# A change to a kernel

A Trainium2 kernel in Tile for eight cores. Each change is traced through the code before it is run; then its result is given, and at the end why.

## The inputs

From the reference program:

~~~python
kernel_name = 'mk_sandwich_d1_jaxref_r8_7ac624'
~~~

The reference program's inputs, by name, type and shape, before any split over the cores:

~~~text
L0_attn_hidden_states: bfloat16 [4, 256, 512]
L0_attn_Wq: bfloat16 [4096, 512]
L0_attn_Wk_down: bfloat16 [256, 512]
L0_attn_Wv_down: bfloat16 [256, 512]
L0_attn_Wk_up: bfloat16 [1024, 256]
L0_attn_Wv_up: bfloat16 [1024, 256]
L0_attn_Wo: bfloat16 [512, 4096]
L0_ffn_gate_w: bfloat16 [16, 512]
L0_ffn_w_gate_up: bfloat16 [16, 256, 512]
L0_ffn_w_down: bfloat16 [16, 512, 128]
L0_ffn_shared_w_gate_up: bfloat16 [1024, 512]
L0_ffn_shared_w_down: bfloat16 [512, 512]
~~~

## The kernel

This version passes the check below.

~~~python
from contextlib import ExitStack
from concourse import mybir
import concourse.bass as bass
from concourse.masks import make_identity
from concourse.libnrt import PhysicalAddress, get_dma_mask_from_physical, logical_to_physical_core_id
BF = mybir.dt.bfloat16
F32 = mybir.dt.float32
ALU = mybir.AluOpType
ACTF = mybir.ActivationFunctionType
AX = mybir.AxisListType
PLAN = """
Qm01 gf Km0 Qe01/a ge/v Qm00 Ke0/v S011 Qe00/a Vm1 R011/v Km1 E011/a Ve1/v S000 Qm10 R000/v Ke1/a E000/a S010
Qe10/v Vm0 Qm11 R010/v E010/a Ve0/v S110 Qm30 C00/v R110/v N000/p Qe11/a E110/a C01/v S100 N011/v N010/p Qm20
R100/v Qe30/a E100/a T000 Qe20/v T011 S310 Qm21 X011/v R310/v X000/a Qm31 C10/v E310/a N100/v Qe21/v T100
Qe31/a O00 X100/v S200 Y00/a S300 R200/v O10 T010 E200/a W00 R300/v S210 X010/v Y10/a S311 C20/v R210/v O01
N200/p E300/a W10 R311/v Y01/v T200 E311/a S111 C30/v X200/v W01 N300/p R111/v E210/a C31/v O20 N310/v T300
S211 N311/v Y20/a X300/v T310 E111/a R211/v T311 O30 W20 Y30/v X310/a E211/a C11/v N110/v W30 N111/v X311/a
C21/v N211/v T111 send0/a xch0 T110 N210/v O31 X111/a X110/v T210 Y31/a T211 X210/v O11 X211/a za0 Y11/a z0
O21 L10/v W11 Y21/a L20/v p10/p W21 m10/p L30/v x10/v p20/p W31 hn0/v hf0 send1/a xch1 he0/v za1 lg0 fix0/p
U00 le0/v g10/v th0/a z1 tab/a g20/v U04 L11/v Bm00 sl00/a U02 Be00/a L21/v p11/p sl04/a M00/v m11/p U01 L31/v
sl02/a A00/v p21/p x11/v Bm01 sl01/a U03 Be01/a A04/v M01/p hn1/v M02/v fix1/p hf1 sl03/a A01/v he1/v A02/v
lg1 U14 le1/v g11/v th1/a U10 M03/p g21/v sl14/a pick/p A03/v Bm10 sl10/a A14/v U13 Be10/a M10/v U11 A10/v
sl13/a Dp0 sl11/a Dp4 M11/v A11/v Bm11 U12 Be11/v M13/v Dp1 A13/v sl12/a Do1 M12/v A12/v Dp3 Dp2 Do3 send2/a
xch2 Do0 Do2 Do4 z2
"""
EPS = 1e-5
SCALE = 1.0 / (128.0 ** 0.5)
ALL8 = [list(range(8))]
def input_shard_spec():
    return {
        "L0_attn_hidden_states": (("core_a", "core_b"), None, None),
        "L0_attn_Wq": ("hbm", None),
        "L0_attn_Wk_up": ("hbm", None),
        "L0_attn_Wv_up": ("hbm", None),
        "L0_attn_Wo": (None, "hbm"),
        "L0_ffn_w_gate_up": ("hbm", None, None),
        "L0_ffn_w_down": ("hbm", None, None),
        "L0_ffn_shared_w_down": (None, "hbm"),
    }
def phys_of(arm, rank):
    return logical_to_physical_core_id(arm.logical - arm.logical % 8 + rank, arm.node_id_4)
def n_engines(arm, src, dst):
    return bin(get_dma_mask_from_physical(phys_of(arm, src) % 128, phys_of(arm, dst))).count("1")
def route(arm, dst_rank):
    phys = phys_of(arm, dst_rank)
    pa = PhysicalAddress.from_phys(phys, node_id=arm.node_id_4)
    return dict(pid=pa.pnc, routing_id=pa.rid, dma_engine_mask=get_dma_mask_from_physical(int(arm) % 128, phys))
def kernel(tc, ins, outs):
    nc = tc.nc
    x = ins["L0_attn_hidden_states"]
    wq, wkd, wvd = ins["L0_attn_Wq"], ins["L0_attn_Wk_down"], ins["L0_attn_Wv_down"]
    wku, wvu, wo = ins["L0_attn_Wk_up"], ins["L0_attn_Wv_up"], ins["L0_attn_Wo"]
    gw, wgu, wdn = ins["L0_ffn_gate_w"], ins["L0_ffn_w_gate_up"], ins["L0_ffn_w_down"]
    sgu, sdn = ins["L0_ffn_shared_w_gate_up"], ins["L0_ffn_shared_w_down"]
    out = outs[0]
    with tc.sbuf_pool(name="const", bufs=1) as cp, tc.sbuf_pool(name="wts", bufs=1) as wp, \
            tc.sbuf_pool(name="act", bufs=1) as ap, tc.sbuf_pool(name="work", bufs=3) as kp, ExitStack() as stack:
        x_sb = [ap.tile([128, 512], BF, name=f"x_sb{c}") for c in range(2)]
        nc.sync.dma_start(out=x_sb[0][:], in_=x[0, 0:128, :])
        nc.sync.dma_start(out=x_sb[1][:], in_=x[0, 128:256, :])
        gw_nat = wp.tile([16, 512], BF, name="gw_nat")
        nc.gpsimd.dma_start(out=gw_nat[:], in_=gw[:, :])
        own = nc.sync.partition_id() % 2
        wkdT = wp.tile([128, 4, 256], BF, name="wkdT")
        wvdT = wp.tile([128, 4, 256], BF, name="wvdT")
        nc.sync.dma_start_transpose(out=wkdT[:], in_=wkd[:, :])
        nc.sync.dma_start_transpose(out=wvdT[:], in_=wvd[:, :])
        wkuT = wp.tile([128, 2, 512], BF, name="wkuT")
        wvuT = wp.tile([128, 2, 512], BF, name="wvuT")
        wq01 = [wp.tile([128, 4, 512], BF, name=f"wqT{g}") for g in range(2)]
        wq23 = wp.tile([128, 4, 1024], BF, name="wqT23")
        wo_2 = [wp.tile([128, 8, 512], BF, name=f"woT{g}") for g in range(2)]
        wqT = [wq01[0][:], wq01[1][:], wq23[:, :, 0:512], wq23[:, :, 512:1024]]
        woT = [wo_2[g // 2][:, (g % 2) * 4:(g % 2) * 4 + 4, :] for g in range(4)]
        nc.sync.dma_start_transpose(out=wq01[0][:], in_=wq[0:512, :])
        nc.sync.dma_start_transpose(out=wkuT[:], in_=wku[:, :])
        nc.sync.dma_start_transpose(out=wvuT[:], in_=wvu[:, :])
        nc.sync.dma_start_transpose(out=wq01[1][:], in_=wq[512:1024, :])
        nc.sync.dma_start_transpose(out=wq23[:], in_=wq[1024:2048, :])
        for g in range(2):
            nc.sync.dma_start_transpose(out=wo_2[g][:], in_=wo[:, g * 1024:(g + 1) * 1024])
        gwT = wp.tile([128, 4, 16], BF, name="gwT")
        sguT = wp.tile([128, 4, 512], BF, name="sguT")
        sdnT = wp.tile([128, 2, 512], BF, name="sdnT")
        wgu_f = wgu.rearrange("e i h -> (e i) h")
        wdn_f = wdn.rearrange("e h i -> (e h) i")
        wguT = [wp.tile([128, 4, 1024], BF, name=f"wguT{n}") for n in range(2)]
        wdnT = [wp.tile([128, 1, 2048], BF, name=f"wdnT{n}") for n in range(2)]
        def load_gu(n, part=None):
            lo, hi = (0, 1024) if part is None else (part * 512, part * 512 + 512)
            nc.sync.dma_start_transpose(out=wguT[n][:, :, lo:hi], in_=wgu_f[n * 1024 + lo:n * 1024 + hi, :])
        def load_dn(n):
            nc.sync.dma_start_transpose(out=wdnT[n][:], in_=wdn_f[n * 2048:(n + 1) * 2048, :])
        def load_gs():
            for n in range(2):
                nc.sync.dma_start_transpose(out=sguT[:, :, n * 256:(n + 1) * 256], in_=sgu[bass.ds(own * 256 + n * 512, 256), :])
        def load_sdn():
            nc.sync.dma_start_transpose(out=sdnT[:], in_=sdn[:, :])
        load_gu(0)
        load_gu(1, 0)
        ident = cp.tile([128, 128], BF, name="ident")
        make_identity(nc, ident[:])
        mask = cp.tile([128, 256], F32, name="mask")
        nc.gpsimd.memset(mask[:], 0.0)
        nc.gpsimd.affine_select(out=mask[:, 128:256], in_=mask[:, 128:256], compare_op=ALU.is_ge, fill=-1e9,
                                base=0, pattern=[[-1, 128]], channel_multiplier=1)
        iota16 = cp.tile([128, 16], F32, name="iota16")
        nc.gpsimd.iota(out=iota16[:], pattern=[[1, 16]], base=0, channel_multiplier=0,
                       allow_small_or_imprecise_dtypes=True)
        pm = cp.tile([128, 2], F32, name="pm")
        nc.gpsimd.memset(pm[:, 0:1], 0.5)
        nc.gpsimd.memset(pm[:, 1:2], -0.5)
        mhalf = cp.tile([128, 1], F32, name="mhalf")
        nc.gpsimd.memset(mhalf[:], -0.5)
        gid = nc.gpsimd.partition_id() % 2
        gath = [ap.tile([128, 8, 256], BF, name=f"gath{c}") for c in range(2)]
        for c in range(2):
            nc.gpsimd.memset(gath[c][:], 0.0)
        epsb = cp.tile([128, 1], F32, name="epsb")
        nc.vector.memset(epsb[:], EPS)
        zeros = cp.tile([128, 512], BF, name="zeros")
        nc.vector.memset(zeros[:], 0.0)
        scr = cp.tile([128, 3], F32, name="scr")
        rank = cp.tile([128, 2], BF, name="rank")
        nc.scalar.activation(out=scr[:, 2:3], in_=epsb[:], func=ACTF.Sqrt)
        vid = nc.vector.partition_id() % 2
        nc.vector.tensor_copy(out=rank[:, 0:1], in_=zeros[:, bass.ds(vid, 1)])
        ET = mybir.EngineType
        order = {ET.PE, ET.DVE, ET.Activation, ET.Pool}
        pp = stack.enter_context(tc.psum_pool(name="ps", bufs=1))
        ms = ExitStack()
        ms.enter_context(tc.manual_schedule(engines=order))
        def bank(c, name):
            return pp.tile([128, 512], F32, name=name, tag=f"y{c}")
        y = [bank(c, f"y{c}") for c in range(2)]
        def wide(name, dt=F32):
            return pp.tile([128, 512], dt, name=name, tag="mm", bufs=4)
        def warm(n):
            wps = wide("wps")
            for _ in range(n):
                nc.tensor.matmul(wps[:], lhsT=zeros[:, 0:128], rhs=zeros[:], start=True, stop=True)
        warm(8)
        st = kp.tile([128, 2, 6], F32, name="x_st")
        mv = kp.tile([128, 2, 2], F32, name="x_mv")
        sd = [kp.tile([128, 1], F32, name="x_sd", bufs=2) for c in range(2)]
        rs = [kp.tile([128, 1], F32, name="x_rs", bufs=2) for c in range(2)]
        xn = [kp.tile([128, 512], BF, name="xn", bufs=2) for c in range(2)]
        xT = ap.tile([128, 4, 256], BF, name="xT")
        def x_stats(c):
            nc.vector.bn_aggr(out=mv[:, c, :], in_=st[:, c, :])
            nc.scalar.activation(out=sd[c][:], in_=mv[:, c, 1:2], func=ACTF.Sqrt, bias=epsb[:])
        def x_norm(c):
            if c:
                nc.vector.reciprocal(out=rs[c][:], in_=sd[c][:])
            nc.vector.tensor_scalar(out=xn[c][:], in0=x_sb[c][:], scalar1=mv[:, c, 0:1], scalar2=rs[c][:],
                                    op0=ALU.subtract, op1=ALU.mult)
        def x_flip(c):
            tp = pp.tile([128, 4, 128], BF, name="tp", tag="mm", bufs=4)
            for k in range(4):
                nc.tensor.transpose(tp[:, k, :], xn[c][:, k * 128:(k + 1) * 128], ident[:])
            eng = nc.vector.tensor_copy if c else nc.scalar.copy
            eng(out=xT[:, :, c * 128:(c + 1) * 128], in_=tp[:])
        nc.vector.bn_stats(out=st[:, 0, :], in_=x_sb[0][:])
        x_stats(0)
        nc.vector.bn_stats(out=st[:, 1, :], in_=x_sb[1][:])
        nc.vector.reciprocal(out=rs[0][:], in_=sd[0][:])
        x_stats(1)
        x_norm(0)
        x_flip(0)
        x_norm(1)
        x_flip(1)
        warm(2)
        nc.scalar.activation(out=scr[:, 0:1], in_=epsb[:], func=ACTF.Exp)
        mxs = ap.tile([128, 2], F32, name="mxs")
        vxe = ap.tile([128, 2], F32, name="vxe")
        xc = [ap.tile([128, 512], F32, name=f"xc{c}") for c in range(2)]
        nc.gpsimd.tensor_copy(out=mxs[:], in_=mv[:, :, 0])
        nc.gpsimd.tensor_scalar(out=vxe[:], in0=mv[:, :, 1], scalar1=EPS, scalar2=None, op0=ALU.add)
        for c in range(2):
            nc.gpsimd.tensor_scalar(out=xc[c][:], in0=x_sb[c][:], scalar1=mxs[:, c:c + 1], scalar2=None, op0=ALU.subtract)
        iota8 = cp.tile([128, 8], F32, name="iota8")
        nc.gpsimd.tensor_copy(out=iota8[:], in_=iota16[:, bass.ds(gid * 8, 8)])
        cmpT = ap.tile([128, 4, 8, 32], BF, name="cmpT")
        xTv = xT[:].rearrange("p k (m jh jp) -> p k jp jh m", jh=4, jp=2)
        for half in range(2):
            lat = pp.tile([128, 4, 4, 32], F32, name="lat", tag="mm", bufs=4)
            for hq in range(4):
                hk = half * 4 + hq
                for k in range(4):
                    for q in range(4):
                        jp, w = q // 2, q % 2
                        wd = wvdT if w else wkdT
                        nc.tensor.matmul(lat[q * 32:(q + 1) * 32, :, hq, :],
                                         lhsT=wd[:, k, hk * 32:(hk + 1) * 32],
                                         rhs=xTv[:, k, jp], start=(k == 0), stop=(k == 3),
                                         tile_position=(0, q * 32))
            eng = nc.scalar.copy if half else nc.vector.tensor_copy
            eng(out=cmpT[:, :, half * 4:half * 4 + 4, :], in_=lat[:])
        kT = ap.tile([128, 4, 256], BF, name="kT")
        v_sb = ap.tile([128, 2, 512], BF, name="v_sb")
        got = [ap.tile([128, 512], BF, name=f"got{c}") for c in range(3)]
        y_sb = [ap.tile([128, 512], BF, name=f"y_sb{c}") for c in range(3)]
        x1 = ap.tile([128, 2, 512], F32, name="x1")
        x1o = ap.tile([128, 512], F32, name="x1o")
        zx = ap.tile([128, 512], F32, name="zx")
        hn = [ap.tile([128, 512], BF, name=f"hn{c}") for c in range(2)]
        hT = [ap.tile([128, 4, 128], BF, name=f"hT{c}") for c in range(2)]
        mixB = [ap.tile([128, 8, 128], BF, name=f"mixB{c}") for c in range(2)]
        aT = [ap.tile([128, 2, 2, 128], BF, name=f"aT{q}") for q in range(5)]
        t = {}
        n_down = [0]
        def small(name, n=1, dt=F32):
            return kp.tile([128, n], dt, name=name, bufs=2)
        def move(e, out, in_):
            (nc.scalar.copy if e == "a" else nc.vector.tensor_copy)(out=out, in_=in_)
        def ps(tag, shape, dt=F32):
            return pp.tile(shape, dt, name="ps_" + tag, tag=tag, bufs=4 if tag == "mm" else 2)
        def gf(e):
            t["gw"] = ps("s", [128, 4, 16], BF)
            for k in range(4):
                nc.tensor.transpose(t["gw"][:, k, :], gw_nat[:, k * 128:(k + 1) * 128], ident[0:16, 0:16])
        def ge(e):
            nc.vector.tensor_copy(out=gwT[:], in_=t["gw"][:])
        def Km(e, hp):
            p = t["K", hp] = ps("mm", [128, 2, 256])
            for i in range(2):
                h = hp * 2 + i
                for c in range(2):
                    nc.tensor.matmul(p[:, i, :], lhsT=wkuT[:, c, h * 128:(h + 1) * 128],
                                     rhs=cmpT[:, c].rearrange("p a b -> p (a b)"), start=(c == 0), stop=(c == 1))
        def Ke(e, hp):
            move(e, kT[:, hp * 2:hp * 2 + 2, :], t["K", hp][:])
        def Vm(e, s):
            p = t["V", s] = ps("mm", [128, 512])
            for c in range(2):
                nc.tensor.matmul(p[:], lhsT=cmpT[:, 2 + c, s * 4:s * 4 + 4, :].rearrange("p a b -> p (a b)"),
                                 rhs=wvuT[:, c, :], start=(c == 0), stop=(c == 1))
        def Ve(e, s):
            move(e, v_sb[:, s, :], t["V", s][:])
        def Qm(e, g, hp):
            if ("q", g) not in t:
                t["q", g] = kp.tile([128, 2, 4, 128], BF, name="qT", bufs=4)
            p = t["Q", g, hp] = ps("mm", [128, 2, 256])
            for i in range(2):
                h = hp * 2 + i
                for k in range(4):
                    nc.tensor.matmul(p[:, i, :], lhsT=wqT[g][:, k, h * 128:(h + 1) * 128], rhs=xT[:, k, :],
                                     start=(k == 0), stop=(k == 3))
        def Qe(e, g, hp):
            move(e, t["q", g][:, :, hp * 2:hp * 2 + 2, :].rearrange("p c i t -> p i c t"),
                 t["Q", g, hp][:].rearrange("p i (c t) -> p i c t", c=2))
        def S(e, g, c, b):
            n, per = 128 * (c + 1), 4 // (c + 1)
            if ("P", g, c) not in t:
                t["P", g, c] = kp.tile([128, 4, n], BF, name="P", tag=f"P{c}", bufs=4)
                t["sum", g, c] = kp.tile([128, 4], F32, name="sums", tag="sums", bufs=8)
                t["max", g, c] = kp.tile([128, 4], F32, name="nmax", tag="nmax", bufs=8)
            p = t["S", g, c, b] = ps("s", [128, per, n])
            for i in range(per):
                nc.tensor.matmul(p[:, i, :], lhsT=t["q", g][:, c, b * per + i, :], rhs=kT[:, g, 0:n], start=True, stop=True)
        def R(e, g, c, b):
            n, per = 128 * (c + 1), 4 // (c + 1)
            sm = t["sm", g, c, b] = kp.tile([128, per, n], F32, name="sm", tag="sm", bufs=6)
            for i in range(per):
                h = b * per + i
                nc.vector.tensor_tensor_reduce(out=sm[:, i, :], in0=t["S", g, c, b][:, i, :], in1=mask[:, 256 - n:256],
                                               scale=-SCALE, scalar=3.0e38, op0=ALU.add, op1=ALU.min,
                                               accum_out=t["max", g, c][:, h:h + 1])
        def E(e, g, c, b):
            per = 4 // (c + 1)
            for i in range(per):
                h = b * per + i
                nc.scalar.activation(out=t["P", g, c][:, h, :], in_=t["sm", g, c, b][:, i, :], func=ACTF.Exp, scale=-1.0,
                                     bias=t["max", g, c][:, h:h + 1], accum_out=t["sum", g, c][:, h:h + 1])
        def C(e, g, c):
            rec = t["rec", g, c] = kp.tile([128, 4], F32, name="rec", tag="rec", bufs=8)
            nc.vector.reciprocal(out=rec[:], in_=t["sum", g, c][:])
        def N(e, g, c, b):
            n, per = 128 * (c + 1), 4 // (c + 1)
            p, rec = t["P", g, c], t["rec", g, c]
            if e == "p":
                hs = slice(b * per, (b + 1) * per)
                r_b = rec[:, hs].rearrange("p (h o) -> p h o", o=1).broadcast_to([128, per, n])
                nc.gpsimd.tensor_tensor(out=p[:, hs, :], in0=p[:, hs, :], in1=r_b, op=ALU.mult)
                return
            for h in range(b * per, (b + 1) * per):
                nc.vector.tensor_scalar(out=p[:, h, :], in0=p[:, h, :], scalar1=rec[:, h:h + 1], scalar2=None, op0=ALU.mult)
        def T(e, g, c, s):
            p = t["T", g, c, s] = ps("mm", [128, 4, 128], BF)
            for h in range(4):
                nc.tensor.transpose(p[:, h, :], t["P", g, c][:, h, s * 128:(s + 1) * 128], ident[:])
        def X(e, g, c, s):
            o = t["PT", g, c, s] = kp.tile([128, 512], BF, name="PT", tag="PT", bufs=6)
            move(e, o[:], t["T", g, c, s][:].rearrange("p h t -> p (h t)"))
        def O(e, g, c):
            p = t["O", g, c] = ps("mm", [128, 512])
            for s in range(c + 1):
                nc.tensor.matmul(p[:], lhsT=v_sb[:, s, g * 128:(g + 1) * 128], rhs=t["PT", g, c, s][:],
                                 start=(s == 0), stop=(s == c))
        def Y(e, g, c):
            o = t["oT", g, c] = kp.tile([128, 512], BF, name="oT", tag="oT", bufs=8)
            move(e, o[:], t["O", g, c][:])
        def W(e, g, c):
            o = t["oT", g, c]
            if g == 3:
                nc.vector.memset(got[c][:, 0:2], 0.0)
            for h in range(4):
                nc.tensor.matmul(y[c][:], lhsT=o[:, h * 128:(h + 1) * 128], rhs=woT[g][:, h, :],
                                 start=(g == 0 and h == 0), stop=(g == 3 and h == 3))
        def send(e, c):
            move(e, y_sb[c][:], t["yp"][:] if c == 2 else y[c][:])
        def xch(e, c):
            ms.close()
            with tc.collective(replica_groups=ALL8, shared_outs=[got[c][:]], sems=1, alternate_barrier_sems=True) as cc:
                (recv,) = cc.sems
                n_inc = set()
                for arm in tc.SwitchCoreId([ET.Pool], n=256):
                    kw = route(arm, arm.logical % 8 ^ 1)
                    n_inc.add(bin(kw["dma_engine_mask"]).count("1"))
                    cc.remote_dma(got[c][:], y_sb[c][:], remote_sem=recv, **kw)
                cc.wait_inc(recv, n_inc.pop(), acquire=[got[c][:]])
            if c == 0:
                load_gs()
            elif c == 1:
                load_gu(1, 1)
                load_sdn()
                load_dn(0)
                load_dn(1)
            ms.enter_context(tc.manual_schedule(engines=order))
        def za(e, c):
            y[c] = bank(c, f"z{c}")
            nc.tensor.matmul(y[c][:], lhsT=ident[:], rhs=y_sb[c][:], start=True, stop=False)
        def z(e, c):
            if e == "v":
                y[c] = ap.tile([128, 512], F32, name=f"zs{c}")
                nc.vector.tensor_tensor(out=y[c][:], in0=y_sb[c][:], in1=got[c][:], op=ALU.add)
                return
            nc.tensor.matmul(t["yo"][:] if c == 2 else y[c][:], lhsT=ident[:], rhs=got[c][:], start=False, stop=True)
        def L1(e, c):
            stz, mvz, ve = small("stz", 6), small("mvz", 2), small("ve")
            t["mvz", c], t["ve", c] = mvz, ve
            nc.vector.bn_stats(out=stz[:], in_=y[c][:])
            nc.vector.bn_aggr(out=mvz[:], in_=stz[:])
            nc.vector.tensor_scalar(out=ve[:], in0=mvz[:, 1:2], scalar1=EPS, scalar2=None, op0=ALU.add)
        def p1(e, c):
            t["rsz", c] = small("rsz")
            nc.gpsimd.tensor_tensor(out=t["rsz", c][:], in0=t["ve", c][:], in1=mhalf[:], op=ALU.pow)
        def L2(e, c):
            t["cov", c] = small("cov")
            nc.vector.tensor_tensor_reduce(out=zx[:], in0=y[c][:], in1=xc[c][:], scale=2.0 / 512, scalar=0.0,
                                           op0=ALU.mult, op1=ALU.add, accum_out=t["cov", c][:])
        def L3(e, c):
            u, rsz = small("u"), t["rsz", c]
            t["v1e", c] = small("v1e")
            nc.vector.scalar_tensor_tensor(out=u[:], in0=t["mvz", c][:, 1:2], scalar=rsz[:], in1=t["cov", c][:],
                                           op0=ALU.mult, op1=ALU.add)
            nc.vector.scalar_tensor_tensor(out=t["v1e", c][:], in0=u[:], scalar=rsz[:], in1=vxe[:, c:c + 1],
                                           op0=ALU.mult, op1=ALU.add)
        def p2(e, c):
            t["rs1", c] = small("rs1")
            nc.gpsimd.tensor_tensor(out=t["rs1", c][:], in0=t["v1e", c][:], in1=mhalf[:], op=ALU.pow)
        def m1(e, c):
            t["m1", c] = small("m1")
            nc.gpsimd.tensor_mul(out=t["m1", c][:], in0=t["mvz", c][:, 0:1], in1=t["rsz", c][:])
        def x1_(e, c):
            nc.vector.scalar_tensor_tensor(out=x1[:, c, :], in0=y[c][:], scalar=t["rsz", c][:], in1=xc[c][:],
                                           op0=ALU.mult, op1=ALU.add)
        def hn_(e, c):
            nc.vector.tensor_scalar(out=hn[c][:], in0=x1[:, c, :], scalar1=t["m1", c][:], scalar2=t["rs1", c][:],
                                    op0=ALU.subtract, op1=ALU.mult)
        def fix(e, c):
            shz = small("shz")
            nc.gpsimd.tensor_sub(out=shz[:], in0=t["m1", c][:], in1=mxs[:, c:c + 1])
            nc.gpsimd.tensor_scalar(out=x1[:, c, :], in0=x1[:, c, :], scalar1=shz[:], scalar2=None, op0=ALU.subtract)
        def pick(e):
            nc.gpsimd.tensor_copy(out=x1o[:], in_=x1[:, bass.ds(gid, 1), :].rearrange("p a d -> p (a d)"))
        def hf(e, c):
            p = t["h", c] = ps("s", [128, 4, 128], BF)
            for k in range(4):
                nc.tensor.transpose(p[:, k, :], hn[c][:, k * 128:(k + 1) * 128], ident[:])
        def he(e, c):
            move(e, hT[c][:], t["h", c][:])
        def lg(e, c):
            p = t["lg", c] = ps("s", [128, 16])
            for k in range(4):
                nc.tensor.matmul(p[:], lhsT=hT[c][:, k, :], rhs=gwT[:, k, :], start=(k == 0), stop=(k == 3))
        def le(e, c):
            t["lgs", c] = small("lgs", 16)
            nc.vector.tensor_copy(out=t["lgs", c][:], in_=t["lg", c][:])
        def g1(e, c):
            m8, i8 = small("m8", 8), small("i8", 8, mybir.dt.uint32)
            dlt, i8f = small("dlt"), small("i8f", 2)
            t["dlt", c], t["i8f", c] = dlt, i8f
            nc.vector.max(out=m8[:], in_=t["lgs", c][:])
            nc.vector.max_index(out=i8[:], in_max=m8[:], in_values=t["lgs", c][:])
            nc.vector.tensor_sub(out=dlt[:], in0=m8[:, 0:1], in1=m8[:, 1:2])
            nc.vector.tensor_copy(out=i8f[:], in_=i8[:, 0:2])
        def th(e, c):
            t["th", c] = small("th")
            nc.scalar.activation(out=t["th", c][:], in_=t["dlt", c][:], func=ACTF.Tanh, scale=0.5)
        def g2(e, c):
            c12, mix, mx2, mxb = small("c12", 2), small("mix", 8), small("mx2", 8), small("mxb", 8, BF)
            t["mix", c] = mxb
            nc.vector.tensor_scalar(out=c12[:], in0=pm[:], scalar1=t["th", c][:], scalar2=0.5, op0=ALU.mult, op1=ALU.add)
            for i, o in enumerate((mix, mx2)):
                nc.vector.tensor_scalar(out=o[:], in0=iota8[:], scalar1=t["i8f", c][:, i:i + 1], scalar2=c12[:, i:i + 1],
                                        op0=ALU.is_equal, op1=ALU.mult)
            nc.vector.tensor_add(out=mxb[:], in0=mix[:], in1=mx2[:])
        def tab(e):
            nc.scalar.activation(out=scr[:, 1:2], in_=epsb[:], func=ACTF.Silu)
        def Bm(e, c, n):
            p = t["B", c, n] = ps("mm", [128, 4, 128])
            for i in range(4):
                nc.tensor.matmul(p[:, i, :], lhsT=t["mix", c][:, n * 4 + i:n * 4 + i + 1].broadcast_to([128, 128]), rhs=ident[:],
                                 start=True, stop=True)
        def Be(e, c, n):
            move(e, mixB[c][:, n * 4:n * 4 + 4, :], t["B", c, n][:])
        def U(e, c, q):
            p = t["U", c, q] = pp.tile([128, 4, 128], F32, name="us", tag="y0") if q == 4 else ps("mm", [128, 4, 128])
            w = sguT[:] if q == 4 else wguT[q // 2][:, :, (q % 2) * 512:(q % 2) * 512 + 512]
            for j in range(4):
                src = j if q == 4 else (0, 2, 1, 3)[j]
                for k in range(4):
                    nc.tensor.matmul(p[:, j, :], lhsT=w[:, k, src * 128:(src + 1) * 128], rhs=hT[c][:, k, :],
                                     start=(k == 0), stop=(k == 3))
        def sl(e, c, q):
            o = t["sl", c, q] = kp.tile([128, 2, 128], BF, name="sl", bufs=6)
            nc.scalar.activation(out=o[:], in_=t["U", c, q][:, 0:2, :], func=ACTF.Silu)
        def M(e, c, q):
            s = t["sl", c, q]
            eng = nc.gpsimd if e == "p" else nc.vector
            eng.tensor_tensor(out=s[:], in0=s[:], in1=mixB[c][:, 2 * q:2 * q + 2, :], op=ALU.mult)
        def A(e, c, q):
            slot = vid if c else 1 - vid
            nc.vector.tensor_tensor(out=aT[q][:, :, bass.ds(slot, 1), :].rearrange("p n a t -> p n (a t)"),
                                    in0=t["U", c, q][:, 2:4, :], in1=t["sl", c, q][:], op=ALU.mult)
        def down(key, c, slot, q, n_done=[0, 0]):
            if key not in t:
                t[key] = bank(c, key)
                n_done[slot] = 0
            for n in range(2):
                w = sdnT[:, n, :] if q == 4 else wdnT[q // 2][:, 0, (q % 2 * 2 + n) * 512:(q % 2 * 2 + n + 1) * 512]
                n_done[slot] += 1
                nc.tensor.matmul(t[key][:], lhsT=aT[q][:, n, slot, :], rhs=w, start=(n_done[slot] == 1),
                                 stop=(slot == 0 and n_done[slot] == 10))
        def Dp(e, q):
            down("yp", 0, 0, q)
        def Do(e, q):
            if ("yo") not in t:
                nc.vector.memset(got[2][:, 0:2], 0.0)
            down("yo", 1, 1, q)
        fns = dict(gf=gf, ge=ge, Km=Km, Ke=Ke, Vm=Vm, Ve=Ve, Qm=Qm, Qe=Qe, S=S, R=R, E=E, C=C, N=N, T=T, X=X, O=O, Y=Y, W=W, send=send,
                   xch=xch, za=za, z=z, L1=L1, p1=p1, L2=L2, L3=L3, p2=p2, m1=m1, hf=hf, he=he, lg=lg, le=le, g1=g1,
                   th=th, g2=g2, tab=tab, U=U, sl=sl, Bm=Bm, Be=Be, M=M, A=A, Dp=Dp, Do=Do, fix=fix, pick=pick, x1=x1_, hn=hn_)
        for op in PLAN.split():
            op, _, e = op.partition("/")
            name = max((f for f in fns if op.startswith(f)), key=len)
            n0_ = nc.get_next_instruction_name()
            fns[name](e, *(int(d) for d in op[len(name):]))
            print("OPMAP", op, n0_, nc.get_next_instruction_name(), flush=True)
        nc.scalar.activation(out=scr[:, 2:3], in_=epsb[:], func=ACTF.Sqrt)
        y2 = t["yo"]
        for c in range(2):
            nc.vector.memset(gath[c][:, 0, 0:2], 0.0)
        stf = kp.tile([128, 6], F32, name="stf")
        mvf = kp.tile([128, 2], F32, name="mvf")
        nmf, sdf, rsf = small("nmf"), small("sdf"), small("rsf")
        cen = [ap.tile([128, 256], F32, name=f"cen{c}") for c in range(2)]
        res_t = ap.tile([128, 2, 256], BF, name="res")
        res = [res_t[:, c, :] for c in range(2)]
        nc.vector.bn_stats(out=stf[:], in_=y2[:])
        nc.vector.bn_aggr(out=mvf[:], in_=stf[:])
        nc.scalar.activation(out=sdf[:], in_=mvf[:, 1:2], func=ACTF.Sqrt, bias=epsb[:])
        nc.vector.tensor_scalar(out=nmf[:], in0=mvf[:, 0:1], scalar1=-1.0, scalar2=None, op0=ALU.mult)
        nc.vector.tensor_scalar(out=cen[0][:], in0=y2[:, 0:256], scalar1=mvf[:, 0:1], scalar2=None, op0=ALU.subtract)
        nc.scalar.activation(out=cen[1][:], in_=y2[:, 256:512], func=ACTF.Identity, bias=nmf[:])
        nc.vector.reciprocal(out=rsf[:], in_=sdf[:])
        for c in range(2):
            nc.vector.scalar_tensor_tensor(out=res[c], in0=cen[c][:], scalar=rsf[:],
                                           in1=x1o[:, c * 256:(c + 1) * 256], op0=ALU.mult, op1=ALU.add)
        ms.close()
        PIECES = [(c, slice(a * 64, a * 64 + 64)) for c in range(2) for a in range(2)]
        with tc.collective(replica_groups=ALL8, shared_outs=[g_[:] for g_ in gath], sems=4, alternate_barrier_sems=True) as cc:
            for arm in tc.SwitchCoreId([ET.Pool], n=256):
                r = arm.logical % 8
                if r:
                    for i, (c, rows) in enumerate(PIECES):
                        cc.remote_dma(gath[c][rows, r, :], res_t[rows, c, :], remote_sem=cc.sems[i], **route(arm, 0))
                else:
                    cc.wait_entry_barrier(synchronizes=[g_[:] for g_ in gath])
                    for i, (c, rows) in enumerate(PIECES):
                        cc.wait_inc(cc.sems[i], sum(n_engines(arm, s, 0) for s in range(1, 8)), acquire=[gath[c][rows]])
        outv = out.rearrange("b (a p) d -> p (b a) d", a=2)
        nc.scalar.dma_start(out=outv[:, 0, :], in_=res_t[:].rearrange("p c d -> p (c d)"))
        for i, (c, rows) in enumerate(PIECES):
            (nc.sync, nc.scalar)[i % 2].dma_start(out=outv[rows, 1:8, c * 256:(c + 1) * 256], in_=gath[c][rows, 1:8, :])
~~~

## The check

Each version is built for the chip and then run in the instruction-level simulator with its race detector on. The run must end, and the outputs must be finite and agree with the reference within bounds. A version can fail by a data race, a semaphore race, a deadlock, NaN or inf, wrong values, a read of memory that it has not written, or a refusal by the build. The simulator fills memory that was never written with NaN and refuses most reads of bytes that still belong to an earlier tile. Tile gives a tile its slot at its first write; tiles of one tag take their slots in the order in which the code first writes them, while other ready work may be reordered; a deadlock over slots is found when the kernel is built.

## Change 1, to the kernel above

~~~diff
--- before.py
+++ after.py
@@ -17,11 +17,11 @@
 S211 N311/v Y20/a X300/v T310 E111/a R211/v T311 O30 W20 Y30/v X310/a E211/a C11/v N110/v W30 N111/v X311/a
 C21/v N211/v T111 send0/a xch0 T110 N210/v O31 X111/a X110/v T210 Y31/a T211 X210/v O11 X211/a za0 Y11/a z0
 O21 L10/v W11 Y21/a L20/v p10/p W21 m10/p L30/v x10/v p20/p W31 hn0/v hf0 send1/a xch1 he0/v za1 lg0 fix0/p
-U00 le0/v g10/v th0/a z1 tab/a g20/v U04 L11/v Bm00 sl00/a U02 Be00/a L21/v p11/p sl04/a M00/v m11/p U01 L31/v
+U00 g10/v th0/a z1 tab/a g20/v U04 L11/v Bm00 sl00/a U02 Be00/a L21/v p11/p sl04/a M00/v m11/p U01 L31/v
 sl02/a A00/v p21/p x11/v Bm01 sl01/a U03 Be01/a A04/v M01/p hn1/v M02/v fix1/p hf1 sl03/a A01/v he1/v A02/v
-lg1 U14 le1/v g11/v th1/a U10 M03/p g21/v sl14/a pick/p A03/v Bm10 sl10/a A14/v U13 Be10/a M10/v U11 A10/v
-sl13/a Dp0 sl11/a Dp4 M11/v A11/v Bm11 U12 Be11/v M13/v Dp1 A13/v sl12/a Do1 M12/v A12/v Dp3 Dp2 Do3 send2/a
-xch2 Do0 Do2 Do4 z2
+lg1 U14 g11/v th1/a U10 M03/p g21/v sl14/a pick/p A03/v Bm10 sl10/a A14/v U13 Be10/a M10/v U11 A10/v sl13/a
+Dp0 sl11/a Dp4 M11/v A11/v Bm11 U12 Be11/v M13/v Dp1 A13/v sl12/a Do1 M12/v A12/v Dp3 Dp2 Do3 send2/a xch2 Do0
+Do2 Do4 z2
 """
 EPS = 1e-5
 SCALE = 1.0 / (128.0 ** 0.5)
@@ -337,14 +337,14 @@
                 return
             nc.tensor.matmul(t["yo"][:] if c == 2 else y[c][:], lhsT=ident[:], rhs=got[c][:], start=False, stop=True)
         def L1(e, c):
-            stz, mvz, ve = small("stz", 6), small("mvz", 2), small("ve")
-            t["mvz", c], t["ve", c] = mvz, ve
+            stz, mvz = small("stz", 6), small("mvz", 2)
+            t["mvz", c] = mvz
             nc.vector.bn_stats(out=stz[:], in_=y[c][:])
             nc.vector.bn_aggr(out=mvz[:], in_=stz[:])
-            nc.vector.tensor_scalar(out=ve[:], in0=mvz[:, 1:2], scalar1=EPS, scalar2=None, op0=ALU.add)
         def p1(e, c):
             t["rsz", c] = small("rsz")
-            nc.gpsimd.tensor_tensor(out=t["rsz", c][:], in0=t["ve", c][:], in1=mhalf[:], op=ALU.pow)
+            nc.gpsimd.tensor_scalar(out=t["rsz", c][:], in0=t["mvz", c][:, 1:2], scalar1=EPS, scalar2=-0.5,
+                                    op0=ALU.add, op1=ALU.pow)
         def L2(e, c):
             t["cov", c] = small("cov")
             nc.vector.tensor_tensor_reduce(out=zx[:], in0=y[c][:], in1=xc[c][:], scale=2.0 / 512, scalar=0.0,
@@ -384,15 +384,12 @@
             p = t["lg", c] = ps("s", [128, 16])
             for k in range(4):
                 nc.tensor.matmul(p[:], lhsT=hT[c][:, k, :], rhs=gwT[:, k, :], start=(k == 0), stop=(k == 3))
-        def le(e, c):
-            t["lgs", c] = small("lgs", 16)
-            nc.vector.tensor_copy(out=t["lgs", c][:], in_=t["lg", c][:])
         def g1(e, c):
             m8, i8 = small("m8", 8), small("i8", 8, mybir.dt.uint32)
             dlt, i8f = small("dlt"), small("i8f", 2)
             t["dlt", c], t["i8f", c] = dlt, i8f
-            nc.vector.max(out=m8[:], in_=t["lgs", c][:])
-            nc.vector.max_index(out=i8[:], in_max=m8[:], in_values=t["lgs", c][:])
+            nc.vector.max(out=m8[:], in_=t["lg", c][:])
+            nc.vector.max_index(out=i8[:], in_max=m8[:], in_values=t["lg", c][:])
             nc.vector.tensor_sub(out=dlt[:], in0=m8[:, 0:1], in1=m8[:, 1:2])
             nc.vector.tensor_copy(out=i8f[:], in_=i8[:, 0:2])
         def th(e, c):
@@ -450,14 +447,12 @@
                 nc.vector.memset(got[2][:, 0:2], 0.0)
             down("yo", 1, 1, q)
         fns = dict(gf=gf, ge=ge, Km=Km, Ke=Ke, Vm=Vm, Ve=Ve, Qm=Qm, Qe=Qe, S=S, R=R, E=E, C=C, N=N, T=T, X=X, O=O, Y=Y, W=W, send=send,
-                   xch=xch, za=za, z=z, L1=L1, p1=p1, L2=L2, L3=L3, p2=p2, m1=m1, hf=hf, he=he, lg=lg, le=le, g1=g1,
+                   xch=xch, za=za, z=z, L1=L1, p1=p1, L2=L2, L3=L3, p2=p2, m1=m1, hf=hf, he=he, lg=lg, g1=g1,
                    th=th, g2=g2, tab=tab, U=U, sl=sl, Bm=Bm, Be=Be, M=M, A=A, Dp=Dp, Do=Do, fix=fix, pick=pick, x1=x1_, hn=hn_)
         for op in PLAN.split():
             op, _, e = op.partition("/")
             name = max((f for f in fns if op.startswith(f)), key=len)
-            n0_ = nc.get_next_instruction_name()
             fns[name](e, *(int(d) for d in op[len(name):]))
-            print("OPMAP", op, n0_, nc.get_next_instruction_name(), flush=True)
         nc.scalar.activation(out=scr[:, 2:3], in_=epsb[:], func=ACTF.Sqrt)
         y2 = t["yo"]
         for c in range(2):
@@ -472,7 +467,8 @@
         nc.vector.bn_aggr(out=mvf[:], in_=stf[:])
         nc.scalar.activation(out=sdf[:], in_=mvf[:, 1:2], func=ACTF.Sqrt, bias=epsb[:])
         nc.vector.tensor_scalar(out=nmf[:], in0=mvf[:, 0:1], scalar1=-1.0, scalar2=None, op0=ALU.mult)
-        nc.vector.tensor_scalar(out=cen[0][:], in0=y2[:, 0:256], scalar1=mvf[:, 0:1], scalar2=None, op0=ALU.subtract)
+        nc.vector.tensor_scalar(out=cen[0][:, 0:128], in0=y2[:, 0:128], scalar1=mvf[:, 0:1], scalar2=None, op0=ALU.subtract)
+        nc.scalar.activation(out=cen[0][:, 128:256], in_=y2[:, 128:256], func=ACTF.Identity, bias=nmf[:])
         nc.scalar.activation(out=cen[1][:], in_=y2[:, 256:512], func=ACTF.Identity, bias=nmf[:])
         nc.vector.reciprocal(out=rsf[:], in_=sdf[:])
         for c in range(2):
~~~

### Trace

1. Hunks in the diff's order.
 - PLAN: `le0/v` and `le1/v` vanish; the last lines are rewrapped.
 - `L1`: the `ve` tile (tag `ve`, [128,1], bufs 2) and its VectorE `tensor_scalar` vanish.
 - `p1`: GpSimd `tensor_tensor` pow becomes GpSimd `tensor_scalar` with add EPS, then pow -0.5, on `mvz[:, 1:2]`.
 - `le` and tile `lgs` vanish; `g1` runs `max` and `max_index` on the PSUM tile `t["lg", c]` (tag `s`, 2 bufs).
 - `fns` loses `le`; the loop loses a name query and a print.
 - Tail: `cen[0]` is split; columns 0:128 stay on VectorE, and 128:256 go to ScalarE with `Identity` and `bias=nmf[:]`.

2. PLAN parsing. Does rewrapping lose or reorder an op? Old: `lg1 U14 le1/v g11/v th1/a U10 M03/p g21/v sl14/a pick/p A03/v Bm10 sl10/a A14/v U13 Be10/a M10/v U11 A10/v`, then `sl13/a Dp0 ...`. New: the same sequence without `le1/v`, with `sl13/a` pulled up a line. The end reads `send2/a xch2 Do0 Do2 Do4 z2` both times. Around the first removal the text is `U00 g10/v th0/a z1`. The name is the longest prefix in `fns`: `lg0` gives `lg`, `g10` gives `g1` with argument 0, `L11` gives `L1` with 1. No remaining token starts with `le`, so the missing key is not looked up. `n0_` had one reader, the print, and both are gone.

3. `L1` and `p1`. Who still reads `t["ve", c]`? The printed readers were only the old `p1`; `L3` reads `t["mvz", c][:, 1:2]`, `t["cov", c]` and `vxe`, and `vxe` is a separate tile. So no KeyError follows.

 The new read is `t["mvz", c][:, 1:2]`, written by `nc.vector.bn_aggr(out=mvz[:], ...)` in `L1` for the same c. PLAN has `L10/v W11 Y21/a L20/v p10/p`, so the write precedes the read in code. The pair crosses VectorE to GpSimd, and the dependency on tile `mvz` gives the wait. `L1` allocates `mvz` twice in total (c = 0, 1) under bufs 2, so neither trip reuses the other's slot. `m1` and `L3` read it later without a rewrite.

 Is the operand legal? `mvz[:, 1:2]` and `rsz` are SBUF [128,1] fp32, and both scalars are fp32 immediates. GpSimd touches no PSUM here. The passing code already runs GpSimd `tensor_scalar` with an immediate add for `vxe`, and pow on GpSimd in `p2`; the combination add then pow in one instruction is a two-op form that VectorE uses elsewhere with other ops. The Trainium skill does not say which ALU ops a GpSimd `tensor_scalar` accepts as `op1`, so a small doubt remains.

 Value: (var + 1e-5)^-0.5, the same quantity as before. Variance is nonnegative, so the base is at least about 1e-5, the result at most about 316, and no NaN arises. For two columns per row, `mvz[:, 1:2]` is index 1, the variance, as the old line used.

4. `p1` neighbours on GpSimd. In order: `p10`, `m10`, `p20`. `m1` reads `rsz` at its own partitions. The Trainium skill's GPSIMD page warns only about a Pool instruction reading partitions another core wrote just before; here core k reads and writes partitions 16k to 16k+15 throughout. The page's warning closes on the operand shapes, all [128,1] starting at partition 0; the order of `m1` after `p1` comes from the dependency on tile `rsz`.

5. `g1` on PSUM, operands. `nc.vector.max(out=m8[:], in_=t["lg", c][:])` reads [128,16] fp32 from PSUM, 64 bytes per partition, into SBUF `m8`. `max_index(in_max=m8, in_values=t["lg", c])` has one SBUF and one PSUM input. The PSUM page of the Trainium skill limits a VectorE instruction to one PSUM tensor input; that count is one here. Both values are fp32, and PSUM fp32 is the exact source the copy used to take, so `max_index` compares the same bits as `max` selected. `lg` accumulates four matmuls, k = 0 start to k = 3 stop, over 16 columns; all 16 are written before the read, for both c.

6. `g1` on PSUM, lifetime. Does the longer hold on a tag `s` slot close a cycle? From `hf0` on, the first writes in tag `s` are `hf0`, `lg0`, `hf1`, `lg1`. TensorE order: `hf0, za1, lg0, U00, z1, U04, Bm00, U02, U01, Bm01, U03, hf1, U14-preceding lg1`; precisely `hf1` then `lg1` then `U14`. VectorE order: `hn0, he0, g10, g20, L11, L21, M00, L31, A00, x11, A04, hn1, M02, A01, he1, A02, g11`.
 - `hf0` takes one slot, `lg0` the other once earlier S tiles are released.
 - `hf1` needs one slot: `he0` has released `hf0`'s.
 - `lg1` needs the other: it is released by `max_index` of `g10`. `g10` waits only on `lg0`.
 `g10` stands before `hn1`, and `hf1` itself needs `hn1`, so `g10` is already past on the VectorE queue when `hf1` can run. No wait goes from `g10` back to `hf1` or `lg1`. The cycle question closes there.

7. Bank collision during `g10`. While VectorE reads `lg0`'s bank, TensorE writes `U00` in tag `mm` or z1 in tag `y1`, which are other banks: y0, y1, four mm and two s make eight. `lg1` may land on `lg0`'s bank only after release of the tile, now after `max_index`. The release follows the last accessor automatically, since dependencies are recorded per instruction.

8. Collectives between. `lg0` and `g10` both come after `xch1` in PLAN (`send1/a xch1 he0/v za1 lg0 fix0/p U00 g10`), so no manual-schedule boundary falls between the PSUM write and its reads. `lg1` and `g11` both stand before `xch2`. Nothing crosses.

9. Tail split. ScalarE order: `sdf` Sqrt, new `cen[0][:, 128:256]`, then `cen[1]`. VectorE order: `bn_stats`, `bn_aggr`, `nmf`, `cen[0][:, 0:128]`, `reciprocal`, then two `scalar_tensor_tensor`.
 - Coverage: 0:128 and 128:256 fill all 256 columns of `cen[0]`; the reader `in0=cen[0][:]` finds no unwritten column.
 - Values: `y2 - mean` against `Identity(y2 + (-mean))`, with `nmf` equal to -mean written beforehand by VectorE. The same form already made `cen[1]`.
 - `y2` is `t["yo"]`, bank y1, [128,512] fp32; its last writer is `z2`.

10. Do the two engines read bank y1 at once? VectorE `cen[0][:, 0:128]` and ScalarE `y2[:, 128:256]` share bank and quadrants, and the Trainium skill says read against read collides too. Within one tensor the scheduler serializes any same-bank pair from two engines, in code order: VectorE piece, then both ScalarE pieces. Cycle test: ScalarE `cen` pieces wait on `nmf` and the VectorE piece; `reciprocal` waits on `sdf`, which is ahead of both on ScalarE; the first `scalar_tensor_tensor` waits on the new ScalarE piece. Every edge points forward, so neither hang nor race follows.

11. Space. `ve` and `lgs` leave, and nothing is added, so no sum is needed. `mhalf` keeps a reader in `p2`.

12. Weighing. No fault was met. The riskiest new access is `max_index` reading `t["lg", c]` in PSUM while the two-slot tag `s` rotates; `hf1` depending on `hn1`, behind `g10` on VectorE, closes it. The residual doubt is a refusal of add-then-pow on GpSimd, for which the printed lines give no sign. The forecast is a pass.

Verdict before the run: it passes the check (chance of passing: 90 in 100).

### Result

The version was refused by the build.

~~~text
AssertionError: tensor_scalar on nc.gpsimd: op0=add and op1=pow must each be one of bypass, add, subtract, mult, max, min, is_equal, is_gt, is_ge, is_le, is_lt, the Pool engine's TENSOR_SCALAR op set (neuron-cc: NCC_IXCG966 "Instruction engine check failed (Pool)"; a bit-vector op pair is a Vector-engine-only form there, NCC_IBIR766). not_equal and the bit-vector ops run on nc.vector.tensor_scalar; divide, pow, mod and abs_max on neither engine's tensor_scalar
~~~

## Trying a fix

The message says that `tensor_scalar` on `nc.gpsimd` with op0=add and op1=pow is outside the Pool engine's op set: add is listed, pow is not, and pow is allowed on neither engine's `tensor_scalar`. The changed `p1` line with `op0=ALU.add, op1=ALU.pow` brings this about; it folded the removed `ve` addition into the power. The other printed GpSimd `tensor_scalar` calls, for `vxe`, `xc` and `fix`, use only add or subtract. The repair tried here supplies (var + EPS)^-0.5 with pow in a form the kernel already builds, and keeps the addition off VectorE. `p2` computes pow by `tensor_tensor` with `mhalf`. So `p1` adds EPS by `tensor_scalar` and raises to the power by `tensor_tensor`, both on GpSimd.

~~~diff
--- before.py
+++ after.py
@@ -344,6 +344,6 @@
         def p1(e, c):
             t["rsz", c] = small("rsz")
-            nc.gpsimd.tensor_scalar(out=t["rsz", c][:], in0=t["mvz", c][:, 1:2], scalar1=EPS, scalar2=-0.5,
-                                    op0=ALU.add, op1=ALU.pow)
+            nc.gpsimd.tensor_scalar(out=t["rsz", c][:], in0=t["mvz", c][:, 1:2], scalar1=EPS, scalar2=None, op0=ALU.add)
+            nc.gpsimd.tensor_tensor(out=t["rsz", c][:], in0=t["rsz", c][:], in1=mhalf[:], op=ALU.pow)
         def L2(e, c):
             t["cov", c] = small("cov")
~~~

Both instruction forms occur in the kernel that passes: the immediate add makes `vxe`, and the `tensor_tensor` pow stands in `p2`. The second one works in place on `rsz`, as `N` does on its tile, so no tile is added, and each core stays on its own partitions. `m1` and the VectorE readers follow the second write in code order. The remaining risk is a second refusal that the first hid, such as `max` or `max_index` on PSUM; nothing printed forbids either. Chance of passing: 88 in 100.

The patched version passed the check.

The run confirms that `p1` builds with a separate add and a `tensor_tensor` pow. The patched version passed the check and was not run on a chip. The patch cures the fault for the check: VectorE's `ve` step stays removed, and (var + EPS)^-0.5 is still computed. It gives up the single Pool instruction in `p1`. `p2` needs no mending. The `g1` and tail hunks passed with it.

## Why change 1 failed

The rule comes from the message: both ops of a `tensor_scalar` on the Pool engine must belong to the set accepted for that instruction form, whatever another form on the same engine accepts. Before the change, `p1` kept to it because the EPS addition was a VectorE `tensor_scalar` with a single op, and the power was a GpSimd `tensor_tensor` with `in1=mhalf[:]`.

On a chip. The build refuses this version, so no program exists and nothing reaches a chip.

The trace in hindsight. Step 3 went wrong. It reached the right line, asked which ops are accepted as `op1`, and then kept only "a small doubt". Its support mixed instruction forms: "pow on GpSimd in `p2`" is `nc.gpsimd.tensor_tensor`, which vouches for nothing in `tensor_scalar`.

The printed code held a sign. Both pows in the starting kernel, in `p1` and `p2`, are `tensor_tensor` instructions with the constant tile `mhalf`, filled with -0.5, and EPS is added beforehand. No `tensor_scalar` on either engine used pow. This does not prove a refusal, but it is a sign, so step 12's claim that "the printed lines give no sign" was too strong. Its "No fault was met" and its forecast of a pass were false.

Step 12 also named `max_index` on PSUM as the riskiest new access, while the build refused the form in `p1`. The first result did not test steps 5 to 10, on reading `lg` from PSUM and on the split `cen[0]`. The patched version keeps those lines and passed, which agrees with the outcome that these steps expected.

To carry over. When a change writes a `tensor_scalar`, with one op or two, check each op against the set that this instruction form accepts on its engine; the same op in `tensor_tensor` on that engine, like pow with `mhalf` here, does not show it.
